# A change to a kernel

A Trainium2 kernel in raw Bass. Each change is traced through the code before it is run; then its result is given, and at the end why.

## The inputs

From the reference program:

~~~python
kernel_name = 'mk_adaln_d1_jaxref_r8_1cfd9a'
~~~

The reference program's inputs, by name, type and shape:

~~~text
L0_attn_x: float32 [4, 1024, 128]
L0_attn_Wq: float32 [128, 128]
L0_attn_bq: float32 [128]
L0_attn_Wk: float32 [128, 128]
L0_attn_bk: float32 [128]
L0_attn_Wv: float32 [128, 128]
L0_attn_bv: float32 [128]
L0_attn_Wo: float32 [128, 128]
L0_attn_bo: float32 [128]
L0_ffn_W1: float32 [8, 128, 512]
L0_ffn_b1: float32 [8, 512]
L0_ffn_W2: float32 [8, 512, 128]
L0_ffn_b2: float32 [8, 128]
L0_ffn_gate_w: float32 [128, 8]
L0_ffn_gate_b: float32 [8]
L0_ffn_temperature: float32 []
L0_c: float32 [4, 128]
L0_wmod: float32 [128, 768]
~~~

## The kernel

This version passes the check below. Parts that the changes do not touch are left out, as marked.

~~~python
from contextlib import ExitStack
import concourse.bass as bass
import numpy as np
from concourse import mybir
def adaln_block(nc, x_d, wq_d, bq_d, wk_d, bk_d, wv_d, bv_d, wo_d, bo_d,
                w1_d, b1_d, w2_d, b2_d, gw_d, gb_d, temp_d, c_d, wmod_d, out_d):
    F32, BF16, U32, F32R = mybir.dt.float32, mybir.dt.bfloat16, mybir.dt.uint32, mybir.dt.float32r
    ALU, ACT, AX = mybir.AluOpType, mybir.ActivationFunctionType, mybir.AxisListType
    ds = bass.ds
    P = 128
    B, S, D = x_d.shape
    E, _, F = w1_d.shape
    H, DK = 16, D // 16
    MOD = 6
    G = 512
    GT = G // P
    KG = S // G
    NG = B * KG
    QT = S // P
    FC = F // P
    SLOTS = 8
    ITERS = B * H // SLOTS
    AHEAD = 2
    QUAD = 4
    NPART = 3
    PAIRS = 6
    ROWS = PAIRS * DK
    SHIFT = 2 * ROWS
    NT = B * QT
    KROWS = SHIFT + NPART
    HW = 16
    OUTS = B * H // 2
    RING = 4
    PV, MISC = 6, 7
    W_LOADS = 13
    SCALE = 1.0 / float(np.sqrt(DK))
    EPS = 1e-5
    ctx = ExitStack()
    with ctx:
        def sb(name, shape, dt=F32):
            return ctx.enter_context(nc.sbuf_tensor(name, shape, dt))
        def sem(name):
            return ctx.enter_context(nc.semaphore(name))
# ... lines 44 to 46 left out
        wT = sb("wT", [P, 4, D])
        ident = sb("ident", [P, P])
        ident_b = sb("ident_b", [P, P], BF16)
        cT = sb("cT", [P, B])
        silu_t = sb("silu_t", [P, 2, B])
        siluT = sb("siluT", [P, B])
        mod_c = sb("mod_c", [P, MOD, B])
        gaB = sb("gaB", [P, B, D])
        gaboB = sb("gaboB", [P, B, D])
        gbiasB = sb("gbiasB", [P, E])
        tempB = sb("tempB", [P, 1])
        rtemp = sb("rtemp", [P, 1])
        b1c = sb("b1c", [P, E * FC])
# ... lines 60 to 69 left out
        xn = sb("xn", [P, KG, GT, D])
        hT = sb("hT", [P, KG, G])
        qf = sb("qf", [P, KG, G])
        kf = sb("kf", [P, KG, G])
        o_st = qf
        oT = kf
        y_sb = xn
        iota_e = sb("iota_e", [P, E])
        b2c = sb("b2c", [P, E])
        gb_c = sb("gb_c", [P, 3, B])
        def placed_in(stack):
            return lambda name, shape, dt=F32: stack.enter_context(nc.sbuf_tensor(name, shape, dt))
        with ExitStack() as attention_phase:
# ... lines 83 to 93 left out
            with ExitStack() as start_phase:
                ss = placed_in(start_phase)
                w_raw = ss("w_raw", [P, 4, D])
                wmod = ss("wmod", [P, MOD * D])
                silu_b = ss("silu_b", [P, B, P])
                gate_t = ss("gate_t", [P, 2, B, D])
                q_parts = ss("q_parts", [P, KG, NPART, G], BF16)
                k_parts = ss("k_parts", [P, KG, NPART, G], BF16)
                bvB = ss("bvB", [P, D])
# ... lines 103 to 108 left out
        with ExitStack() as ffn_phase:
# ... lines 110 to 113 left out
            wT_parts = sf("wT_parts", [P, NT * P], BF16)
            wts = sf("wts", [P, 4, NG * GT])
            top_if = sf("top_if", [P, 2, NG * GT])
            acc = sf("acc", [P, G])
            acc_t = sf("acc_t", [P, G])
            acc_gb = sf("acc_gb", [P, G])
            w_bc = sf("w_bc", [P, 2, G])
            out_sb = sf("out_sb", [P, GT, D])
            with ExitStack() as routing_phase:
                sr = placed_in(routing_phase)
                w_parts = sr("w_parts", [P, NT, NPART, E], BF16)
                w_rest = sr("w_rest", [P, 2, NT, E])
                hot = sr("hot", [P, 2, NG * GT, E])
                eight_v = sr("eight_v", [P, NT, 8])
                eight_i = sr("eight_i", [P, NT, 8], U32)
                logits = sr("logits", [P, NT, E])
            hid = sf("hid", [P, FC, G])
            hid_hl = sf("hid_hl", [P, 2, 2 * FC, G], F32R)
        psum = ctx.enter_context(nc.psum_tensor("psum", [P, 8 * 512], F32))
        def bank(n, k=1):
            return psum[:, n * 512:(n + k) * 512]
        q_dram = nc.dram_tensor("q_dram", (B * H, DK, NPART, S), BF16, kind="Internal").ap()
        k_dram = nc.dram_tensor("k_dram", (B * H, DK, NPART, S), BF16, kind="Internal").ap()
# ... lines 137 to 140 left out
        c_exp_done, silu_done, mod_done, mod_ready, w_transposed, wT_ready = (
            sem(n) for n in ("c_exp_done", "silu_done", "mod_done", "mod_ready", "w_transposed", "wT_ready"))
        stats_done, var_ready, rstd_ready, xn_ready, xT_ready, hT_ready = (
            sem(n) for n in ("stats_done", "var_ready", "rstd_ready", "xn_ready", "xT_ready", "hT_ready"))
# ... lines 145 to 152 left out
            sem(n) for n in ("st_ready", "exp_done", "mx_ready", "mx_free", "k_chain", "nmax_split", "nmaxT_ready", "nmaxT_evac"))
        pv_done, pv_evac, oT_ready, rsum_ready, o_done, v_staged = (
            sem(n) for n in ("pv_done", "pv_evac", "oT_ready", "rsum_ready", "o_done", "v_staged"))
        o_staged, xg_ready, ao_ready, ao_evac, y_mm, y_scaled, x2_ready = (
            sem(n) for n in ("o_staged", "xg_ready", "ao_ready", "ao_evac", "y_mm", "y_scaled", "x2_ready"))
        xn2_ready, x2T_ready, h2_ready, h2_kept, g_mm, g_evac = (
            sem(n) for n in ("xn2_ready", "x2T_ready", "h2_ready", "h2_kept", "g_mm", "g_evac"))
        g_chain, w_chain, e_exp, wexp_ready = sem("g_chain"), sem("w_chain"), sem("e_exp"), sem("wexp_ready")
        h_mm, gelu_done, y2_mm, y2_evac, acc_chain, out_ready = (
            sem(n) for n in ("h_mm", "gelu_done", "y2_mm", "y2_evac", "acc_chain", "out_ready"))
        out_stored, w12_loaded, w_split, h2_low = sem("out_stored"), sem("w12_loaded"), sem("w_split"), sem("h2_low")
        wp_ready, wpT_ready, wpT_evac, wb_mm, wb_evac, low_pool, low_dve, gated, outT_mm, sel_ready = (
            sem(n) for n in ("wp_ready", "wpT_ready", "wpT_evac", "wb_mm", "wb_evac", "low_pool", "low_dve", "gated",
                             "outT_mm", "sel_ready"))
        ws_chain = sem("ws_chain")
        qs_chain, sm_chain, fin_chain = sem("qs_chain"), sem("sm_chain"), sem("fin_chain")
        waits_apart = sem("waits_apart")
        def wait_apart(eng, semaphore, value):
            eng.wait_ge(semaphore, value)
            eng.sem_inc(waits_apart, 1)
# ... lines 173 to 176 left out
        def _(sp):
            sp.sem_inc(out_stored, 16)
            for k in range(KG):
                sp.sem_inc(q_written[k], 16)
                sp.sem_inc(k_written[k], 16)
            sp.dma_start(cT[:, :], c_d.rearrange("b d -> d b"), allow_slow_non_contiguous=True).then_inc(small_loaded, 16)
            sp.dma_start(wmod[:, :], wmod_d).then_inc(small_loaded, 16)
            for half in range(2):
                part = slice(half * NG // 2, (half + 1) * NG // 2)
                sp.dma_start(x_sb[:, part, :, :], x_v[part].rearrange("g p t d -> p g (t d)"))\
                  .then_inc(x_loaded[half], 16)
            for n, w in enumerate((wq_d, wk_d, wv_d, wo_d)):
                sp.dma_start(w_raw[:, n, :], w).then_inc(w_loaded, 16)
# ... lines 190 to 197 left out
            def store_parts(g):
                b, k = g // KG, g % KG
                for split, parts, dram, written in ((q_split, q_parts, q_dram, q_written),
                                                    (k_split, k_parts, k_dram, k_written)):
                    sp.wait_ge(split, 2 + g + 1)
                    rows = dram[b * H:(b + 1) * H, :, :, k * G:(k + 1) * G]
                    sp.dma_start(rows.rearrange("h d n t -> (h d) n t"), parts[:, k, :, :]).then_inc(written[k], 16)
            STACK = [(0, 3, 0), (3, 2, 1), (5, 1, 2)]
            def load_q(i, s):
                r = (s % 2) * ROWS
                for at, n, _ in STACK:
                    src = q_dram[ds(i * SLOTS + s, 1), :, 0:n, :].rearrange("a d n t -> (a d) n t")
                    sp.dma_start(q_stack[r + at * DK:r + (at + n) * DK, s, :], src).then_inc(q_loaded[s], 16)
            def load_k(i, s):
                r = (s % 2) * ROWS
                for at, n, part in STACK:
                    src = k_dram[ds(i * SLOTS + s, 1), :, part:part + 1, :].rearrange("a d n t -> (a d) n t")
                    sp.dma_start(k_stack[r + at * DK:r + (at + n) * DK, s // 2, :],
                                 src.broadcast_to([DK, n, S])).then_inc(k_loaded[s // 2], 16)
# ... lines 217 to 232 left out
            def store_shift(m_count, s):
                sp.wait_ge(nmaxT_evac, 1 + m_count)
                sp.dma_start(q_stack[SHIFT:KROWS, s, :], nmaxT[:, s, :]).then_inc(shift_loaded[s], 16)
# ... lines 236 to 264 left out
        def _(pool):
# ... lines 266 to 269 left out
            def link(ins):
                chain[0] += 1
                ins.then_inc(pool_chain, 1)
                pool.wait_ge(pool_chain, chain[0])
# ... lines 274 to 294 left out
            def rstd_of(count):
                pool.wait_ge(var_ready, count)
                link(nc.gpsimd.tensor_scalar(vareps[:, :], var[:, 3, :], EPS, None, ALU.add))
                for part in (slice(0, KG * GT), slice(KG * GT, NT)):
                    nc.gpsimd.tensor_tensor(rstd[:, part], vareps[:, part], mhalf[:, part],
                                            ALU.pow).then_inc(rstd_ready, 1)
# ... lines 301 to 312 left out
            def stage_v(i, quad, pv_count):
                wait_apart(pool, pv_done, pv_count)
                W = QUAD * QT * DK
                v_v = v_all[:, ds(i * 2 * W + quad * W, W)].rearrange("p (s a k d) -> p a s k d", a=2, k=QT, d=DK)
                for a in range(2):
                    ins = nc.gpsimd.tensor_copy(v_stage[:, quad * QUAD + a:(quad + 1) * QUAD:2, :, a * HW:a * HW + DK],
                                                v_v[:, a, :, :, :])
                ins.then_inc(v_staged, 1)
# ... lines 321 to 363 left out
            HALF_OUTS = H // 2
# ... lines 365 to 394 left out
        def _(act):
# ... lines 396 to 414 left out
            def modulate(g, k, b):
                wait_apart(act, xT_ready, 2 + g + 1)
                nc.scalar.activation(hT[:, k, :], bank(k), ACT.Identity,
                                     bias=mod_c[:, 0, ds(b, 1)], scale=mod_c[:, 1, ds(b, 1)]).then_inc(hT_ready, 1)
            def project(g, k, b):
                for mm_done, split, written, full, parts, src, bias, evac in (
                        (q_mm, q_split, q_written, qf, q_parts, 2, bq, q_evac),
                        (k_mm, k_split, k_written, kf, k_parts, 4, bk, k_evac)):
                    act.wait_ge(mm_done, g + 1)
                    act.wait_ge(split, g + 1)
                    nc.scalar.activation(full[:, k, :], bank(src + k), ACT.Identity, bias=bias[:, :])
                    act.wait_ge(written[k], (b + 1) * 16)
                    nc.scalar.activation(parts[:, k, 0, :], bank(src + k), ACT.Identity,
                                         bias=bias[:, :]).then_inc(evac, 1)
# ... lines 429 to 437 left out
            def evac_shift(m, s):
                act.wait_ge(nmaxT_ready, m + 1)
                nc.scalar.activation(nmaxT[:, s, :], bank(MISC)[0:NPART * QT, 0:P // 2].bitcast(BF16),
                                     ACT.Copy).then_inc(nmaxT_evac, 1)
            def evac_pv(n, s):
                act.wait_ge(pv_done, RING + QT * n)
                nc.scalar.activation(pv_sb[:, s // 2 % 2, :], bank(PV), ACT.Copy).then_inc(pv_evac, 1)
            for m in range(AHEAD - 1):
                evac_shift(m, m)
            def attention(i, first=False, last=False):
                for s in range(SLOTS):
                    n = SLOTS * i + s
                    for kt in range(QT):
                        act.wait_ge(pv_done, QT * n + kt + 1)
                        for half in range(2):
                            if kt == 1 and half == 1 and s % 2 == 0 and not (first and s == 0):
                                evac_pv(n, (s - 2) % SLOTS)
                            if kt == 3 and half == 1 and (not last or s <= SLOTS - AHEAD):
                                evac_shift(n + AHEAD - 1, (s + AHEAD - 1) % SLOTS)
                            act.wait_ge(st_ready, 16 * n + 2 * kt + half + 1)
                            nc.scalar.activation(probs[:, kt % RING, half * 512:(half + 1) * 512], bank(half),
                                                 ACT.Exp, scale=SCALE).then_inc(exp_done, 1)
                if last:
                    evac_pv(SLOTS * i + SLOTS, SLOTS - 2)
# ... lines 462 to 465 left out
            with act.Fori(0, B) as b:
                for k in range(KG):
                    g = b * KG + k
                    act.wait_ge(ao_ready, KG + g + 1)
                    nc.scalar.activation(oT[:, k, :], bank(k), ACT.Copy).then_inc(ao_evac, 1)
            with act.Fori(0, B) as b:
                for k in range(KG):
# ... lines 473 to 476 left out
                                         bias=mod_c[:, 3, ds(b, 1)], scale=mod_c[:, 4, ds(b, 1)])
                    nc.scalar.activation(h2[:, 0, ds(g * G, G)], bank(4 + k), ACT.Identity,
                                         bias=mod_c[:, 3, ds(b, 1)], scale=mod_c[:, 4, ds(b, 1)]).then_inc(h2_ready, 1)
            act.wait_ge(w_chain, 1)
            nc.scalar.activation(wts[:, 1, :], wts[:, 0, :], ACT.Exp).then_inc(e_exp, 1)
            act.wait_ge(sel_ready, 1)
            for n in range(NT // 8):
                act.wait_ge(wpT_ready, n + 1)
                nc.scalar.activation(wT_parts[0:NPART * E, n * 8 * P:(n + 1) * 8 * P], bank(4 + n)[0:NPART * E, :].bitcast(BF16),
                                     ACT.Copy).then_inc(wpT_evac, 1)
            def experts(g, first=False):
                for e in range(E):
                    unit = g * E + e
                    for fc in range(FC):
                        n, u = e * FC + fc, (e % 2) * FC + fc
                        act.wait_ge(h_mm, g * E * FC + n + 1)
                        if fc == 0:
                            act.wait_ge(y2_mm, unit + 1)
                        if fc < FC - 1:
                            act.wait_ge(low_pool, unit * (FC - 1) + fc + 1)
                        else:
                            act.wait_ge(low_dve, unit + 1)
                        nc.scalar.activation(hid[:, fc, :], bank(n % 4), ACT.Gelu, bias=b1c[:, n:n + 1])
                        nc.scalar.activation(hid_hl[:, 0, u, :], bank(n % 4), ACT.Gelu,
                                             bias=b1c[:, n:n + 1]).then_inc(gelu_done, 1)
                    act.wait_ge(wb_mm, unit + 1)
                    act.wait_ge(y2_evac, unit + 1)
                    nc.scalar.activation(w_bc[:, e % 2, :], bank(6), ACT.Copy).then_inc(wb_evac, 1)
                    if e == 1 and not first:
                        gate(g - 1)
            def gate(g):
                wait_apart(act, y2_evac, 2 + (g + 1) * E)
                nc.scalar.activation(acc_gb[:, :], acc[:, :], ACT.Copy,
                                     scale=gb_c[:, 0, ds(g // KG, 1)]).then_inc(gated, 1)
            experts(0, first=True)
            with act.Fori(1, NG) as g:
                experts(g)
            gate(NG - 1)
        @block.vector
        def _(dve):
# ... lines 517 to 522 left out
            dve.sem_inc(low_dve, 1)
            dve.sem_inc(out_ready, 1)
            dve.sem_inc(g_evac, 2)
            dve.sem_inc(y_scaled, 2)
            chain = [0]
            def link(ins):
                chain[0] += 1
                ins.then_inc(dve_chain, 1)
                dve.wait_ge(dve_chain, chain[0])
            for e in range(E):
                last = nc.vector.memset(iota_e[:, e:e + 1], float(e))
            def silu_and_gates():
                dve.wait_ge(c_exp_done, 1)
                link(nc.vector.tensor_scalar(silu_t[:, 1, :], silu_t[:, 0, :], 1.0, None, ALU.add))
                link(nc.vector.reciprocal(silu_t[:, 0, :], silu_t[:, 1, :]))
                link(nc.vector.tensor_tensor(siluT[:, :], cT[:, :], silu_t[:, 0, :], ALU.mult))
                for b in range(B):
                    last = nc.vector.tensor_copy(silu_b[:, b, :], siluT[:, b:b + 1].broadcast_to([P, P]))
                last.then_inc(silu_done, 1)
                dve.wait_ge(mod_done, 1)
                modp = bank(2)[:, 0:MOD * B].rearrange("p (m b) -> p m b", b=B)
                link(nc.vector.tensor_copy(mod_c[:, :, :], modp))
                for m in (1, 4):
                    last = nc.vector.tensor_scalar(mod_c[:, m, :], mod_c[:, m, :], 1.0, None, ALU.add)
                link(last)
                for src, t0, t1, dst in (
                        (bank(3), gate_t[:, 0, :, :].rearrange("p b d -> p (b d)"),
                         gate_t[:, 1, :, :].rearrange("p b d -> p (b d)"), gaB[:, :, :].rearrange("p b d -> p (b d)")),
                        (mod_c[:, 5, :], gb_c[:, 1, :], gb_c[:, 2, :], gb_c[:, 0, :])):
                    link(nc.vector.tensor_scalar(t0, src, 0.0, 2.0, ALU.is_ge, ALU.mult))
                    link(nc.vector.tensor_scalar(t1, src, -1.0, None, ALU.mult))
                    link(nc.vector.tensor_tensor(t1, src, t1, ALU.max))
                    link(nc.vector.tensor_scalar(t1, t1, 0.25, None, ALU.max))
                    link(nc.vector.scalar_tensor_tensor(dst, t0, -1.0, t1, ALU.add, ALU.mult))
            def rows(g, t):
                return x_sb[:, ds(g, 1), t, :].rearrange("p a d -> p (a d)")
            def row_stats(g):
                for t in range(GT):
                    ins = nc.vector.bn_stats(stats[:, ds(g * GT + t, 1), :].rearrange("p a n -> p (a n)"), rows(g, t))
                return ins
            def row_moments():
                m0, v0, m1, v1 = (stats[:, :, n] for n in (1, 2, 4, 5))
                link(nc.vector.tensor_tensor(mean[:, :], m0, m1, ALU.add))
                link(nc.vector.tensor_tensor(var[:, 0, :], m0, m1, ALU.subtract))
                link(nc.vector.tensor_tensor(var[:, 1, :], v0, v1, ALU.add))
                link(nc.vector.tensor_tensor(var[:, 2, :], var[:, 0, :], var[:, 0, :], ALU.mult))
                link(nc.vector.tensor_scalar(var[:, 0, :], var[:, 2, :], 0.25, None, ALU.mult))
                nc.vector.scalar_tensor_tensor(var[:, 3, :], var[:, 1, :], 1.0 / D, var[:, 0, :],
                                               ALU.mult, ALU.add).then_inc(var_ready, 1)
                link(nc.vector.tensor_scalar(mean[:, :], mean[:, :], 0.5, None, ALU.mult))
            def normalise_rows(g, k, done, transposed):
                dve.wait_ge(transposed, g + 1)
                for t in range(GT):
                    one = [a[:, ds(g * GT + t, 1)] for a in (mean, rstd)]
                    ins = nc.vector.tensor_scalar(xn[:, k, t, :], rows(g, t), one[0], one[1], ALU.subtract, ALU.mult)
                ins.then_inc(done, 1)
            silu_and_gates()
            for half in range(2):
                dve.wait_ge(x_loaded[half], 16)
                with dve.Fori(half * NG // 2, (half + 1) * NG // 2) as g:
                    row_stats(g).then_inc(stats_done, 1)
            dve.wait_ge(stats_done, NG)
            row_moments()
            dve.wait_ge(w_loaded, W_LOADS * 16)
            for b in range(B):
                last = nc.vector.tensor_tensor(gaboB[:, b, :], gaB[:, b, :], boB[:, :], ALU.mult)
            nc.vector.reciprocal(rtemp[:, :], tempB[:, :]).then_inc(mod_ready, 1)
            dve.wait_ge(rstd_ready, 1)
            HQ = H * QT * DK
            def split_qv(g, k, b):
# ... lines 593 to 602 left out
                part = [q_parts[:, k, n, :] for n in range(NPART)]
                nc.vector.tensor_tensor(qf[:, k, :], qf[:, k, :], part[0], ALU.subtract).then_inc(qs_chain, 1)
                dve.wait_ge(qs_chain, g * 2 + 1)
                nc.vector.tensor_copy(part[1], qf[:, k, :]).then_inc(qs_chain, 1)
                dve.wait_ge(qs_chain, g * 2 + 2)
                nc.vector.tensor_tensor(part[2], qf[:, k, :], part[1], ALU.subtract).then_inc(q_split, 1)
            def qkv_rows(g, k):
                normalise_rows(g, k, xn_ready, xT_ready)
# ... lines 611 to 619 left out
            def reduce_max(m, s, qt):
                dve.wait_ge(mx_ready, QT * m + qt + 1)
                nc.vector.tensor_reduce(nmax[:, s, qt:qt + 1], bank(2 + 2 * (qt % 2), 2), AX.X, ALU.max,
                                        negate=True).then_inc(mx_free, 1)
            def row_sums(m, s):
                dve.wait_ge(oT_ready, m + 1)
                o_ps = bank(MISC)[:, 0:GT * 4 * HW].rearrange("p (x e) -> p x e", e=HW)
                nc.vector.reciprocal(rsum[:, s // 2 % 2, :], o_ps[:, :, DK]).then_inc(rsum_ready, 1)
            def normalise(m, s):
                dve.wait_ge(rsum_ready, m + 1)
                o_ps = bank(MISC)[:, 0:GT * 4 * HW].rearrange("p (x e) -> p x e", e=HW)
                nc.vector.tensor_tensor(
                    o_all[:, ds(m, 1), :, :, :].rearrange("p o t k (a d) -> p (o t k a) d", a=2),
                    o_ps[:, :, 0:DK],
                    rsum[:, s // 2 % 2, :].rearrange("p (x a) -> p x a", a=1).broadcast_to([P, 4 * GT, DK]),
                    ALU.mult).then_inc(o_done, 1)
            for m in range(AHEAD):
                for qt in range(QT):
                    reduce_max(m, m, qt)
            def attention(i, first=False, last=False):
                for s in range(SLOTS):
                    for kt in range(QT):
# ... lines 642 to 656 left out
            with dve.Fori(0, B) as b:
                for k in range(KG):
                    g = b * KG + k
                    dve.wait_ge(y_mm, g + 1)
                    for t in range(GT):
                        last = nc.vector.tensor_tensor(y_sb[:, k, t, :], bank(2 + k)[:, t * D:(t + 1) * D],
                                                       gaB[:, ds(b, 1), :].rearrange("p a d -> p (a d)"), ALU.mult)
                    last.then_inc(y_scaled, 1)
                    dve.wait_ge(y_scaled, 2 + g + 1)
                    dve.wait_ge(xg_ready, g + 1)
                    xg = x_sb[:, ds(g, 1), :, :].rearrange("p a t d -> p (a t d)")
                    nc.vector.tensor_tensor(xg, y_sb[:, k, :, :].rearrange("p t d -> p (t d)"), xg,
                                            ALU.add).then_inc(x2_ready, 1)
                    wait_apart(dve, x2_ready, g + 1)
                    row_stats(g).then_inc(stats_done, 1)
            dve.wait_ge(stats_done, 2 * NG)
            row_moments()
            dve.wait_ge(rstd_ready, 3)
            def h2_rows(g, k):
                normalise_rows(g, k, xn2_ready, x2T_ready)
            def router(g, k):
                dve.wait_ge(g_mm, g + 1)
                nc.vector.tensor_tensor(logits[:, ds(g * GT, GT), :],
                                        bank(6 + k)[:, 0:GT * E].rearrange("p (t e) -> p t e", e=E),
                                        gbiasB[:, :].rearrange("p (a e) -> p a e", a=1).broadcast_to([P, GT, E]),
                                        ALU.add).then_inc(g_evac, 1)
            h2_rows(0, 0)
            h2_rows(1, 1)
# ... lines 685 to 700 left out
            for n in range(2):
                last = nc.vector.tensor_copy(top_if[:, n, :], eight_i[:, :, n])
            link(last)
            nc.vector.tensor_tensor(wts[:, 0, :], eight_v[:, :, 1], eight_v[:, :, 0], ALU.subtract).then_inc(w_chain, 1)
            dve.wait_ge(e_exp, 1)
            link(nc.vector.tensor_scalar(wts[:, 2, :], wts[:, 1, :], 1.0, None, ALU.add))
            link(nc.vector.reciprocal(wts[:, 3, :], wts[:, 2, :]))
            link(nc.vector.tensor_tensor(wts[:, 2, :], wts[:, 1, :], wts[:, 3, :], ALU.mult))
            def each(a):
                return a.rearrange("p (t a) -> p t a", a=1).broadcast_to([P, NT, E])
# ... lines 711 to 720 left out
            for n in range(NPART):
                ins = nc.vector.tensor_copy(w_parts[:, :, n, :], rest[n])
                if n < NPART - 1:
                    link(ins)
                    link(nc.vector.tensor_tensor(rest[n + 1], rest[n], w_parts[:, :, n, :], ALU.subtract))
            ins.then_inc(wp_ready, 1)
            def combine(g, e):
                unit = g * E + e
                dve.wait_ge(y2_mm, 2 + unit + 1)
                dve.wait_ge(wb_evac, 1 + unit + 1)
                if e == 0:
                    dve.wait_ge(gated, g + 1)
                    nc.vector.scalar_tensor_tensor(acc[:, :], bank(4 + e % 2), b2c[:, e:e + 1], w_bc[:, e % 2, :],
                                                   ALU.add, ALU.mult).then_inc(y2_evac, 1)
                else:
                    nc.vector.scalar_tensor_tensor(acc_t[:, :], bank(4 + e % 2), b2c[:, e:e + 1], w_bc[:, e % 2, :],
                                                   ALU.add, ALU.mult).then_inc(acc_chain, 1)
                    dve.wait_ge(acc_chain, g * (E - 1) + e)
                    dve.wait_ge(y2_evac, 2 + unit)
                    nc.vector.tensor_tensor(acc[:, :], acc[:, :], acc_t[:, :], ALU.add).then_inc(y2_evac, 1)
            def finish(g):
                dve.wait_ge(outT_mm, g + 1)
                dve.wait_ge(out_stored, (g + 1) * 16)
                nc.vector.tensor_tensor(out_sb[:, :, :].rearrange("p t d -> p (t d)"), bank(7),
                                        x_sb[:, ds(g, 1), :, :].rearrange("p a t d -> p (a t d)"),
                                        ALU.add).then_inc(out_ready, 1)
            def experts(g, first=False):
                for e in range(E):
                    unit = g * E + e
                    if not (first and e == 0):
                        combine(g if e else g - 1, (e - 1) % E)
                    dve.wait_ge(gelu_done, 4 + (unit + 1) * FC)
                    u = (e % 2) * FC + FC - 1
                    nc.vector.tensor_tensor(hid_hl[:, 1, u, :], hid[:, FC - 1, :], hid_hl[:, 0, u, :].bitcast(F32),
                                            ALU.subtract).then_inc(low_dve, 1)
                    if e == 3 and not first:
                        finish(g - 1)
            experts(0, first=True)
            with dve.Fori(1, NG) as g:
                experts(g)
            combine(NG - 1, E - 1)
            finish(NG - 1)
        @block.tensor
        def _(pe):
# ... lines 765 to 780 left out
            nc.tensor.transpose(bank(1)[:, 0:E * FC], b1_raw[:, :], ident[0:E * FC, 0:E * FC])
            nc.tensor.transpose(bank(1)[:, E * FC:E * FC + E], b2_raw[:, :], ident[0:E, 0:E]).then_inc(w_transposed, 1)
            pe.wait_ge(wT_ready, 3)
            pe.wait_ge(mod_ready, 1)
            def transpose_rows(g, k, base, ready, read, done):
                pe.wait_ge(ready, g + 1)
                pe.wait_ge(read, g + 1)
                for t in range(GT):
                    ins = nc.tensor.transpose(bank(base + k)[:, t * P:(t + 1) * P], xn[:, k, t, :], ident[:, :])
                ins.then_inc(done, 1)
            def qkv(g, k):
                pe.wait_ge(hT_ready, 2 + g + 1)
                pe.wait_ge(q_evac, g + 1)
                mm(bank(2 + k), wT[:, 0, :], hT[:, k, :], start=True, stop=True).then_inc(q_mm, 1)
                pe.wait_ge(k_evac, g + 1)
                mm(bank(4 + k), wT[:, 1, :], hT[:, k, :], start=True, stop=True).then_inc(k_mm, 1)
                pe.wait_ge(v_evac, g + 1)
                for t in range(GT):
                    ins = mm(bank(6 + k)[:, t * D:(t + 1) * D], hT[:, k, t * P:(t + 1) * P], wT[:, 2, :],
                             start=True, stop=True)
                ins.then_inc(v_mm, 1)
            def x_rows(g, k):
                transpose_rows(g, k, 0, xn_ready, hT_ready, xT_ready)
# ... lines 804 to 815 left out
            def scores_for_max(i, s, m, qt, halves=(0, 1)):
                if qt == 0 and 0 in halves:
                    pe.wait_ge(q_loaded[s], 3 * 16 * (i + 1))
                    pe.wait_ge(k_loaded[s // 2], 2 * 3 * 16 * (i + 1))
                if 0 in halves:
                    pe.wait_ge(mx_free, QT * m + qt + 1)
                for half in halves:
                    last = mm(bank(2 + 2 * (qt % 2) + half), q_stack[0:SHIFT, s, qt * P:(qt + 1) * P],
                              k_stack[0:SHIFT, s // 2, half * 512:(half + 1) * 512], start=True, stop=True)
                if 1 in halves:
                    last.then_inc(mx_ready, 1)
            def scores(i, s, kt, half):
                n = SLOTS * i + s
                if kt == 0 and half == 0:
                    pe.wait_ge(shift_loaded[s], 16 * (i + 1))
                pe.wait_ge(exp_done, 16 * n + 2 * kt + half + 1)
                mm(bank(half), k_stack[0:KROWS, s // 2, kt * P:(kt + 1) * P],
                   q_stack[0:KROWS, s, half * 512:(half + 1) * 512], start=True, stop=True).then_inc(st_ready, 1)
            def transpose_shift(m, s, o_count):
                pe.wait_ge(nmax_split, m + 1)
                pe.wait_ge(o_done, 1 + o_count)
                pe.wait_ge(nmaxT_evac, 1 + m)
                nc.tensor.transpose(bank(MISC)[0:NPART * QT, 0:P // 2].bitcast(BF16),
                                    nmax_p[:, s, :, :].rearrange("p n t -> p (n t)"), ident_b[:, :])\
                  .then_inc(nmaxT_ready, 1)
            def transpose_out(m, s, shift_count):
                pe.wait_ge(pv_evac, 1 + m + 1)
                pe.wait_ge(nmaxT_evac, 1 + shift_count)
                pe.wait_ge(o_done, 1 + m)
                for t in range(GT):
                    last = mm(bank(MISC)[:, t * 4 * HW:(t + 1) * 4 * HW], pv_sb[:, s // 2 % 2, t * P:(t + 1) * P],
                              to_rows[:, :, :].rearrange("p h e -> p (h e)"), start=True, stop=True)
                last.then_inc(oT_ready, 1)
# ... lines 849 to 871 left out
                    def ahead(qt, *halves):
                        if not last or s < SLOTS - AHEAD:
                            scores_for_max(i + (s + AHEAD) // SLOTS, (s + AHEAD) % SLOTS, n + AHEAD, qt, halves)
# ... lines 875 to 900 left out
            with pe.Fori(0, B) as b:
                for k in range(KG):
                    g = b * KG + k
                    pe.wait_ge(o_staged, g + 1)
                    pe.wait_ge(ao_evac, g + 1)
                    for t in range(GT):
                        last = nc.tensor.transpose(bank(k)[:, t * P:(t + 1) * P], o_st[:, k, t * D:(t + 1) * D],
                                                   ident[:, :])
                    last.then_inc(ao_ready, 1)
                    pe.wait_ge(ao_evac, 2 + g + 1)
                    pe.wait_ge(y_scaled, g + 1)
                    for t in range(GT):
                        last = mm(bank(2 + k)[:, t * D:(t + 1) * D], oT[:, k, t * P:(t + 1) * P], wT[:, 3, :],
                                  start=True, stop=True)
                    last.then_inc(y_mm, 1)
            def h2_rows(g, k):
                transpose_rows(g, k, 4, xn2_ready, h2_ready, x2T_ready)
            def router(g, k):
                pe.wait_ge(h2_ready, 2 + g + 1)
                pe.wait_ge(g_evac, g + 1)
                for t in range(GT):
                    ins = mm(bank(6 + k)[:, t * E:(t + 1) * E], hT[:, k, t * P:(t + 1) * P], gate_w[:, :],
                             start=True, stop=True)
                ins.then_inc(g_mm, 1)
# ... lines 925 to 933 left out
            pe.wait_ge(g_evac, 2 + NG)
            pe.wait_ge(h2_low, KG + NG)
            pe.wait_ge(w_split, 1 + E)
            pe.wait_ge(wp_ready, 1)
            for n in range(NT):
                ins = nc.tensor.transpose(
                    bank(4 + n // 8)[0:NPART * E, (n % 8) * P // 2:(n % 8 + 1) * P // 2].bitcast(BF16),
                    w_parts[:, n, :, :].rearrange("p n e -> p (n e)"), ident_b[:, :])
                if n % 8 == 7:
                    ins.then_inc(wpT_ready, 1)
            pe.wait_ge(wpT_evac, NT // 8)
            pe.wait_ge(sel_ready, 1)
            PASSES = ((0, 0), (1, 0), (0, 1))
            def up(g, e):
                unit = g * E + e
                for fc in range(FC):
                    n = e * FC + fc
                    pe.wait_ge(gelu_done, g * E * FC + n + 1)
                    for j, (a, b) in enumerate(PASSES):
                        ins = mm(bank(n % 4), w1[:, a, e, fc * P:(fc + 1) * P], h2[:, b, ds(g * G, G)],
                                 start=j == 0, stop=j == 2)
                    ins.then_inc(h_mm, 1)
                pe.wait_ge(wb_evac, unit + 1)
                mm(bank(6), sel[:, e, :], wT_parts[:, ds(g * G, G)], start=True, stop=True).then_inc(wb_mm, 1)
            def down(g, e):
                unit = g * E + e
                pe.wait_ge(y2_evac, unit + 1)
                for fc in range(FC):
                    pe.wait_ge(gelu_done, 4 + unit * FC + fc + 1)
                    if fc < FC - 1:
                        pe.wait_ge(low_pool, (FC - 1) * (unit + 1) + fc + 1)
                    else:
                        pe.wait_ge(low_dve, 1 + unit + 1)
                    for j, (a, b) in enumerate(PASSES):
                        ins = mm(bank(4 + e % 2), w2[:, a, e, fc * P:(fc + 1) * P],
                                 hid_hl[:, b, (e % 2) * FC + fc, :], start=fc + j == 0, stop=fc == FC - 1 and j == 2)
                ins.then_inc(y2_mm, 1)
            def rows_again(g):
                pe.wait_ge(gated, 1 + g + 1)
                pe.wait_ge(out_ready, g + 1)
                for t in range(GT):
                    ins = nc.tensor.transpose(bank(7)[:, t * P:(t + 1) * P], acc_gb[:, t * P:(t + 1) * P], ident[:, :])
                ins.then_inc(outT_mm, 1)
            def experts(g, first=False):
                for e in range(E):
                    up(g, e)
                    if not (first and e == 0):
                        down(g if e else g - 1, (e - 1) % E)
                    if e == 2 and not first:
                        rows_again(g - 1)
            experts(0, first=True)
            with pe.Fori(1, NG) as g:
                experts(g)
            down(NG - 1, E - 1)
            rows_again(NG - 1)
_INS = ["L0_attn_x", "L0_attn_Wq", "L0_attn_bq", "L0_attn_Wk", "L0_attn_bk", "L0_attn_Wv", "L0_attn_bv",
        "L0_attn_Wo", "L0_attn_bo", "L0_ffn_W1", "L0_ffn_b1", "L0_ffn_W2", "L0_ffn_b2", "L0_ffn_gate_w",
        "L0_ffn_gate_b", "L0_ffn_temperature", "L0_c", "L0_wmod"]
def kernel(**inputs):
# ... lines 993 to 998 left out
    for name in _INS:
# ... lines 1000 to 1003 left out
        args.append(nc.dram_tensor(f"in_{name}", a.shape, _mybir.dt.from_np(a.dtype), kind="ExternalInput").ap())
    shape = inputs["L0_attn_x"].shape
    out = nc.dram_tensor("out_0", shape, _mybir.dt.float32, kind="ExternalOutput").ap()
# ... lines 1007 to 1010 left out
~~~

## The check

Each version is built for the chip and then run in the instruction-level simulator with its race detector on. The run must end, and the outputs must be finite and agree with the reference within bounds. A version can fail by a data race, a semaphore race, a deadlock, NaN or inf, wrong values, a read of memory that it has not written, or a refusal by the build. The simulator fills memory that was never written with NaN and refuses most reads of bytes that still belong to an earlier tile.

## Change 1, to the kernel above

~~~diff
--- before.py
+++ after.py
@@ -51,7 +51,7 @@
         silu_t = sb("silu_t", [P, 2, B])
         siluT = sb("siluT", [P, B])
         mod_c = sb("mod_c", [P, MOD, B])
-        gaB = sb("gaB", [P, B, D])
+        wo_ga = sb("wo_ga", [P, B, D])
         gaboB = sb("gaboB", [P, B, D])
         gbiasB = sb("gbiasB", [P, E])
         tempB = sb("tempB", [P, 1])
@@ -73,7 +73,6 @@
         kf = sb("kf", [P, KG, G])
         o_st = qf
         oT = kf
-        y_sb = xn
         iota_e = sb("iota_e", [P, E])
         b2c = sb("b2c", [P, E])
         gb_c = sb("gb_c", [P, 3, B])
@@ -96,6 +95,7 @@
                 w_raw = ss("w_raw", [P, 4, D])
                 wmod = ss("wmod", [P, MOD * D])
                 silu_b = ss("silu_b", [P, B, P])
+                gaB = ss("gaB", [P, B, D])
                 gate_t = ss("gate_t", [P, 2, B, D])
                 q_parts = ss("q_parts", [P, KG, NPART, G], BF16)
                 k_parts = ss("k_parts", [P, KG, NPART, G], BF16)
@@ -153,8 +153,8 @@
             sem(n) for n in ("st_ready", "exp_done", "mx_ready", "mx_free", "k_chain", "nmax_split", "nmaxT_ready", "nmaxT_evac"))
         pv_done, pv_evac, oT_ready, rsum_ready, o_done, v_staged = (
             sem(n) for n in ("pv_done", "pv_evac", "oT_ready", "rsum_ready", "o_done", "v_staged"))
-        o_staged, xg_ready, ao_ready, ao_evac, y_mm, y_scaled, x2_ready = (
-            sem(n) for n in ("o_staged", "xg_ready", "ao_ready", "ao_evac", "y_mm", "y_scaled", "x2_ready"))
+        o_staged, xg_ready, ao_ready, ao_evac, y_mm, x2_ready = (
+            sem(n) for n in ("o_staged", "xg_ready", "ao_ready", "ao_evac", "y_mm", "x2_ready"))
         xn2_ready, x2T_ready, h2_ready, h2_kept, g_mm, g_evac = (
             sem(n) for n in ("xn2_ready", "x2T_ready", "h2_ready", "h2_kept", "g_mm", "g_evac"))
         g_chain, w_chain, e_exp, wexp_ready = sem("g_chain"), sem("w_chain"), sem("e_exp"), sem("wexp_ready")
@@ -477,38 +477,49 @@
                                          bias=mod_c[:, 3, ds(b, 1)], scale=mod_c[:, 4, ds(b, 1)])
                     nc.scalar.activation(h2[:, 0, ds(g * G, G)], bank(4 + k), ACT.Identity,
                                          bias=mod_c[:, 3, ds(b, 1)], scale=mod_c[:, 4, ds(b, 1)]).then_inc(h2_ready, 1)
-            act.wait_ge(w_chain, 1)
-            nc.scalar.activation(wts[:, 1, :], wts[:, 0, :], ACT.Exp).then_inc(e_exp, 1)
-            act.wait_ge(sel_ready, 1)
-            for n in range(NT // 8):
-                act.wait_ge(wpT_ready, n + 1)
-                nc.scalar.activation(wT_parts[0:NPART * E, n * 8 * P:(n + 1) * 8 * P], bank(4 + n)[0:NPART * E, :].bitcast(BF16),
-                                     ACT.Copy).then_inc(wpT_evac, 1)
-            def experts(g, first=False):
+            def hidden(g, e):
+                unit = g * E + e
+                for fc in range(FC):
+                    n, u = e * FC + fc, (e % 2) * FC + fc
+                    act.wait_ge(h_mm, g * E * FC + n + 1)
+                    if fc == 0:
+                        act.wait_ge(y2_mm, unit + 1)
+                    if fc < FC - 1:
+                        act.wait_ge(low_pool, unit * (FC - 1) + fc + 1)
+                    else:
+                        act.wait_ge(low_dve, unit + 1)
+                    nc.scalar.activation(hid[:, fc, :], bank(n % 4), ACT.Gelu, bias=b1c[:, n:n + 1])
+                    nc.scalar.activation(hid_hl[:, 0, u, :], bank(n % 4), ACT.Gelu,
+                                         bias=b1c[:, n:n + 1]).then_inc(gelu_done, 1)
+            def weights_out(g, e):
+                unit = g * E + e
+                act.wait_ge(wb_mm, unit + 1)
+                act.wait_ge(y2_evac, unit + 1)
+                nc.scalar.activation(w_bc[:, e % 2, :], bank(6), ACT.Copy).then_inc(wb_evac, 1)
+            def experts(g):
                 for e in range(E):
-                    unit = g * E + e
-                    for fc in range(FC):
-                        n, u = e * FC + fc, (e % 2) * FC + fc
-                        act.wait_ge(h_mm, g * E * FC + n + 1)
-                        if fc == 0:
-                            act.wait_ge(y2_mm, unit + 1)
-                        if fc < FC - 1:
-                            act.wait_ge(low_pool, unit * (FC - 1) + fc + 1)
-                        else:
-                            act.wait_ge(low_dve, unit + 1)
-                        nc.scalar.activation(hid[:, fc, :], bank(n % 4), ACT.Gelu, bias=b1c[:, n:n + 1])
-                        nc.scalar.activation(hid_hl[:, 0, u, :], bank(n % 4), ACT.Gelu,
-                                             bias=b1c[:, n:n + 1]).then_inc(gelu_done, 1)
-                    act.wait_ge(wb_mm, unit + 1)
-                    act.wait_ge(y2_evac, unit + 1)
-                    nc.scalar.activation(w_bc[:, e % 2, :], bank(6), ACT.Copy).then_inc(wb_evac, 1)
-                    if e == 1 and not first:
+                    hidden(g, e)
+                    weights_out(g, e)
+                    if e == 1:
                         gate(g - 1)
             def gate(g):
                 wait_apart(act, y2_evac, 2 + (g + 1) * E)
                 nc.scalar.activation(acc_gb[:, :], acc[:, :], ACT.Copy,
                                      scale=gb_c[:, 0, ds(g // KG, 1)]).then_inc(gated, 1)
-            experts(0, first=True)
+            hidden(0, 0)
+            act.wait_ge(w_chain, 1)
+            nc.scalar.activation(wts[:, 1, :], wts[:, 0, :], ACT.Exp).then_inc(e_exp, 1)
+            hidden(0, 1)
+            act.wait_ge(sel_ready, 1)
+            for n in range(NT // 8):
+                act.wait_ge(wpT_ready, n + 1)
+                nc.scalar.activation(wT_parts[0:NPART * E, n * 8 * P:(n + 1) * 8 * P], bank(6 + n % 2)[0:NPART * E, :].bitcast(BF16),
+                                     ACT.Copy).then_inc(wpT_evac, 1)
+            weights_out(0, 0)
+            weights_out(0, 1)
+            for e in range(2, E):
+                hidden(0, e)
+                weights_out(0, e)
             with act.Fori(1, NG) as g:
                 experts(g)
             gate(NG - 1)
@@ -523,7 +534,7 @@
             dve.sem_inc(low_dve, 1)
             dve.sem_inc(out_ready, 1)
             dve.sem_inc(g_evac, 2)
-            dve.sem_inc(y_scaled, 2)
+            dve.sem_inc(x2_ready, 2)
             chain = [0]
             def link(ins):
                 chain[0] += 1
@@ -579,13 +590,17 @@
             silu_and_gates()
             for half in range(2):
                 dve.wait_ge(x_loaded[half], 16)
-                with dve.Fori(half * NG // 2, (half + 1) * NG // 2) as g:
-                    row_stats(g).then_inc(stats_done, 1)
+                with dve.Fori(half * B // 2, (half + 1) * B // 2) as b:
+                    for k in range(KG):
+                        ins = row_stats(b * KG + k)
+                    ins.then_inc(stats_done, KG)
             dve.wait_ge(stats_done, NG)
             row_moments()
             dve.wait_ge(w_loaded, W_LOADS * 16)
+            dve.wait_ge(wT_ready, 1)
             for b in range(B):
                 last = nc.vector.tensor_tensor(gaboB[:, b, :], gaB[:, b, :], boB[:, :], ALU.mult)
+                last = nc.vector.tensor_tensor(wo_ga[:, b, :], gaB[:, b, :], wT[:, 3, :], ALU.mult)
             nc.vector.reciprocal(rtemp[:, :], tempB[:, :]).then_inc(mod_ready, 1)
             dve.wait_ge(rstd_ready, 1)
             HQ = H * QT * DK
@@ -658,16 +673,10 @@
                 for k in range(KG):
                     g = b * KG + k
                     dve.wait_ge(y_mm, g + 1)
-                    for t in range(GT):
-                        last = nc.vector.tensor_tensor(y_sb[:, k, t, :], bank(2 + k)[:, t * D:(t + 1) * D],
-                                                       gaB[:, ds(b, 1), :].rearrange("p a d -> p (a d)"), ALU.mult)
-                    last.then_inc(y_scaled, 1)
-                    dve.wait_ge(y_scaled, 2 + g + 1)
                     dve.wait_ge(xg_ready, g + 1)
                     xg = x_sb[:, ds(g, 1), :, :].rearrange("p a t d -> p (a t d)")
-                    nc.vector.tensor_tensor(xg, y_sb[:, k, :, :].rearrange("p t d -> p (t d)"), xg,
-                                            ALU.add).then_inc(x2_ready, 1)
-                    wait_apart(dve, x2_ready, g + 1)
+                    nc.vector.tensor_tensor(xg, bank(2 + k), xg, ALU.add).then_inc(x2_ready, 1)
+                    wait_apart(dve, x2_ready, 2 + g + 1)
                     row_stats(g).then_inc(stats_done, 1)
             dve.wait_ge(stats_done, 2 * NG)
             row_moments()
@@ -701,7 +710,13 @@
             for n in range(2):
                 last = nc.vector.tensor_copy(top_if[:, n, :], eight_i[:, :, n])
             link(last)
+            def low_part(g, e):
+                dve.wait_ge(gelu_done, 4 + (g * E + e + 1) * FC)
+                u = (e % 2) * FC + FC - 1
+                nc.vector.tensor_tensor(hid_hl[:, 1, u, :], hid[:, FC - 1, :], hid_hl[:, 0, u, :].bitcast(F32),
+                                        ALU.subtract).then_inc(low_dve, 1)
             nc.vector.tensor_tensor(wts[:, 0, :], eight_v[:, :, 1], eight_v[:, :, 0], ALU.subtract).then_inc(w_chain, 1)
+            low_part(0, 0)
             dve.wait_ge(e_exp, 1)
             link(nc.vector.tensor_scalar(wts[:, 2, :], wts[:, 1, :], 1.0, None, ALU.add))
             link(nc.vector.reciprocal(wts[:, 3, :], wts[:, 2, :]))
@@ -744,18 +759,16 @@
                 nc.vector.tensor_tensor(out_sb[:, :, :].rearrange("p t d -> p (t d)"), bank(7),
                                         x_sb[:, ds(g, 1), :, :].rearrange("p a t d -> p (a t d)"),
                                         ALU.add).then_inc(out_ready, 1)
-            def experts(g, first=False):
-                for e in range(E):
-                    unit = g * E + e
-                    if not (first and e == 0):
-                        combine(g if e else g - 1, (e - 1) % E)
-                    dve.wait_ge(gelu_done, 4 + (unit + 1) * FC)
-                    u = (e % 2) * FC + FC - 1
-                    nc.vector.tensor_tensor(hid_hl[:, 1, u, :], hid[:, FC - 1, :], hid_hl[:, 0, u, :].bitcast(F32),
-                                            ALU.subtract).then_inc(low_dve, 1)
-                    if e == 3 and not first:
+            def experts(g, start=0):
+                for e in range(start, E):
+                    if e == 2 and start:
+                        combine(0, 0)
+                    combine(g if e else g - 1, (e - 1) % E)
+                    low_part(g, e)
+                    if e == 3 and not start:
                         finish(g - 1)
-            experts(0, first=True)
+            low_part(0, 1)
+            experts(0, start=2)
             with dve.Fori(1, NG) as g:
                 experts(g)
             combine(NG - 1, E - 1)
@@ -908,9 +921,10 @@
                                                    ident[:, :])
                     last.then_inc(ao_ready, 1)
                     pe.wait_ge(ao_evac, 2 + g + 1)
-                    pe.wait_ge(y_scaled, g + 1)
+                    pe.wait_ge(x2_ready, g + 1)
                     for t in range(GT):
-                        last = mm(bank(2 + k)[:, t * D:(t + 1) * D], oT[:, k, t * P:(t + 1) * P], wT[:, 3, :],
+                        last = mm(bank(2 + k)[:, t * D:(t + 1) * D], oT[:, k, t * P:(t + 1) * P],
+                                  wo_ga[:, ds(b, 1), :].rearrange("p a d -> p (a d)"),
                                   start=True, stop=True)
                     last.then_inc(y_mm, 1)
             def h2_rows(g, k):
@@ -934,18 +948,8 @@
             pe.wait_ge(g_evac, 2 + NG)
             pe.wait_ge(h2_low, KG + NG)
             pe.wait_ge(w_split, 1 + E)
-            pe.wait_ge(wp_ready, 1)
-            for n in range(NT):
-                ins = nc.tensor.transpose(
-                    bank(4 + n // 8)[0:NPART * E, (n % 8) * P // 2:(n % 8 + 1) * P // 2].bitcast(BF16),
-                    w_parts[:, n, :, :].rearrange("p n e -> p (n e)"), ident_b[:, :])
-                if n % 8 == 7:
-                    ins.then_inc(wpT_ready, 1)
-            pe.wait_ge(wpT_evac, NT // 8)
-            pe.wait_ge(sel_ready, 1)
             PASSES = ((0, 0), (1, 0), (0, 1))
             def up(g, e):
-                unit = g * E + e
                 for fc in range(FC):
                     n = e * FC + fc
                     pe.wait_ge(gelu_done, g * E * FC + n + 1)
@@ -953,7 +957,8 @@
                         ins = mm(bank(n % 4), w1[:, a, e, fc * P:(fc + 1) * P], h2[:, b, ds(g * G, G)],
                                  start=j == 0, stop=j == 2)
                     ins.then_inc(h_mm, 1)
-                pe.wait_ge(wb_evac, unit + 1)
+            def weigh(g, e):
+                pe.wait_ge(wb_evac, g * E + e + 1)
                 mm(bank(6), sel[:, e, :], wT_parts[:, ds(g * G, G)], start=True, stop=True).then_inc(wb_mm, 1)
             def down(g, e):
                 unit = g * E + e
@@ -974,14 +979,30 @@
                 for t in range(GT):
                     ins = nc.tensor.transpose(bank(7)[:, t * P:(t + 1) * P], acc_gb[:, t * P:(t + 1) * P], ident[:, :])
                 ins.then_inc(outT_mm, 1)
-            def experts(g, first=False):
-                for e in range(E):
+            def experts(g, start=0):
+                for e in range(start, E):
                     up(g, e)
-                    if not (first and e == 0):
-                        down(g if e else g - 1, (e - 1) % E)
-                    if e == 2 and not first:
+                    weigh(g, e)
+                    down(g if e else g - 1, (e - 1) % E)
+                    if e == 2 and not start:
                         rows_again(g - 1)
-            experts(0, first=True)
+            up(0, 0)
+            up(0, 1)
+            down(0, 0)
+            pe.wait_ge(wp_ready, 1)
+            pe.wait_ge(sel_ready, 1)
+            for n in range(NT):
+                if n % 8 == 0 and n >= 16:
+                    pe.wait_ge(wpT_evac, n // 8 - 1)
+                ins = nc.tensor.transpose(
+                    bank(6 + n // 8 % 2)[0:NPART * E, (n % 8) * P // 2:(n % 8 + 1) * P // 2].bitcast(BF16),
+                    w_parts[:, n, :, :].rearrange("p n e -> p (n e)"), ident_b[:, :])
+                if n % 8 == 7:
+                    ins.then_inc(wpT_ready, 1)
+            pe.wait_ge(wpT_evac, NT // 8)
+            weigh(0, 0)
+            weigh(0, 1)
+            experts(0, start=2)
             with pe.Fori(1, NG) as g:
                 experts(g)
             down(NG - 1, E - 1)
~~~

### Trace

1. Hunks in order.
 - `gaB` leaves the long-lived buffers; `wo_ga` [P, B, D] replaces it; the name `y_sb` goes.
 - `gaB` becomes a `start_phase` buffer.
 - Semaphore `y_scaled` is dropped.
 - ACT: `hidden(0, 0)` runs before the router exponential and `hidden(0, 1)` before the weight-transpose copies, which now read banks 6 and 7. It touches `hid`, `hid_hl`, `gelu_done`, `w_chain`, `e_exp`, `wpT_evac`.
 - DVE: `x2_ready` starts at 2; the first statistics increment `stats_done` by `KG`; `wT_ready` is waited for and `wo_ga` written; the projection is added straight from bank 2+k; `low_part(0, 0)` moves ahead of `e_exp`, and `low_part(0, 1)` follows `wp_ready`.
 - PE: the projection uses `wo_ga`; `up(0, 0)`, `up(0, 1)`, `down(0, 0)` precede the `w_parts` transposes; `weigh` is split from `up`.

2. `gaB` and `wo_ga`. `gaB` is written in `silu_and_gates` with `link` after each operation, and read for `gaboB` and `wo_ga` before the increment of `mod_ready`. The later read by the projection now names `wo_ga`. Column scaling gives (o·Wo)·ga = o·(Wo·ga), since `gaB` varies along the output column. The algebra holds.

3. Does `dve.wait_ge(wT_ready, 1)` cover `wT[:, 3, :]`? PE waits for `wT_ready` 3 before using the weights, so there are three parts. The increments are in omitted lines, so which part the first covers is undecided. This is left open and carries no weight.

4. `stats_done`. For half 0, b runs 0..B/2-1, each trip adds KG, and both halves sum to B·KG = NG. The later wait for 2·NG is met by one increment per g. The count agrees.

5. Projection. With KG = 2, PE for g=0 waits `x2_ready` 1 and g=1 waits 2, both met by the initial 2; g=2 waits 3, reached when DVE has added g=0 out of the same bank 2. DVE waits `y_mm` g+1 before reading and `x2_ready` 2+g+1 before the row statistics. One PSUM input and one SBUF input on VectorE are within the PSUM rule of the Trainium skill's page "PSUM — Partial Sum Buffer". The bank reuse is closed.

6. Does the new order deadlock? PE `up(0, 0)` needs `gelu_done` 1..4, met by the initial 4. ACT `hidden(0, 0)` needs `low_dve` 1 and `low_pool` up to 3, the initial credits implied by the counts. ACT then waits `w_chain`, incremented by DVE before `low_part(0, 0)`. `low_part(0, 0)` waits `gelu_done` 8, reached after `hidden(0, 0)`. DVE then waits `e_exp`, issued by ACT without needing `hidden(0, 1)`. `hidden(0, 1)` needs `low_dve` 2, already made. `down(0, 0)` waits `low_dve` 2 and `low_pool` 4..6. No cycle appears in the printed lines; the Pool order is omitted.

7. `weigh(0, 0)` waits `wb_evac` 1, and `weigh(0, 1)` waits 2, made by `weights_out(0, 0)`, which ACT issues after the copies. `weights_out(0, 1)` waits `y2_evac` 2, the initial value. `combine(0, 0)` waits `y2_mm` 3 and `wb_evac` 2. Chunks n=0 and n=1 of the transposes use banks 6 and 7, chunk 2 reuses bank 6 after `wpT_evac` 1, and chunk 3 reuses bank 7 after 2. `weigh(0, 0)` enters bank 6 only after all copies. These counts agree.

8. Moving `hidden(0, 0)` forward removes what ACT waited for before its first write of `hid`: `wait_ge(w_chain, 1)`, `wait_ge(sel_ready, 1)` and the `wpT_ready` waits. PE likewise loses `wp_ready`, `wpT_evac` and `sel_ready` ahead of `up(0, 0)`. What did those waits protect? In the allocation, `w_parts`, `w_rest`, `hot`, `eight_v`, `eight_i`, `logits` are placed inside `with ExitStack() as routing_phase:`, and `hid = sf("hid", ...)` and `hid_hl = sf("hid_hl", ...)` are placed after that stack closes. The diff has no hunk there. The freed space is therefore what `hid` and `hid_hl` occupy.

9. Sizes for B=4 (the old code used banks 4..3+B, so B is at most 4) and E=8, taken as an example, with NT=32 and FC=4:
 - `w_parts` 32·3·8·2 = 1536 bytes, at 0..1536.
 - `w_rest` 2048, to 3584; `hot` 2048, to 5632.
 - `eight_v`, `eight_i`, `logits` 1024 each, to 8704.
 - `hid` 4·512·4 = 8192, at 0..8192; `hid_hl` from 8192.

 So `hid[:, 0, :]` (0..2048) covers `w_parts` and the head of `w_rest`. Other values of E move the bounds, but `w_parts` and `hid` still begin together.

10. Is there an ordering between the two uses? Unit 0: ACT writes `hid[:, fc, :]` after `h_mm`, with no wait on the DVE reads of `eight_v` and `eight_i` that end with `w_chain`; that wait comes after `hidden(0, 0)`. PE's `g_evac` wait covers the writes of `logits` in `router` but not its later readers. So the top-two values can be overwritten while DVE reads them.

11. Could timing or another line close it for `w_parts`? After `e_exp`, DVE writes `w_parts[:, :, n, :]` and `rest[n + 1]`. ACT, having issued the exponential, enters `hidden(0, 1)`; its fc=0 write of `hid[:, 0, :]` waits `h_mm` 5, `y2_mm` 2 and `low_pool` 4. None of these depends on DVE's routing chain in printed lines. Its `low_dve` 2 wait comes only at fc=3 and was incremented before that chain. Both engines then write the same bytes unordered.

12. PE's read of `w_parts` is worse. It follows `wp_ready`, while `down(0, 0)` ahead of it depends only on unit 0's low parts. ACT's `hidden(0, 1)` does not wait for the transposes: `wpT_evac` comes from ACT itself, after `hidden(0, 1)`. Pool's low-part read of `hid[:, 0..2, :]` for unit 0 also has no printed order against DVE's new `w_parts` writes, since DVE waits for no `low_pool`. The Trainium skill's page "Trainium Architecture — The Big Picture" states that engines run in parallel and synchronise only through semaphores, so nothing else supplies the order.

13. Weighing. The `wT_ready` value is undecided, and the counts in steps 4 to 7 close. The overlap of `hid` with the routing buffers stands: ACT's writes against DVE's reads and writes and PE's read have no semaphore path. Wrong or NaN weights could follow, but the race detector should meet the unordered accesses first. The forecast is a data race in SBUF between the early expert activations and the routing buffers.

Verdict before the run: it fails with a data race (chance of passing: 4 in 100).

### Result

The version failed with a data race.

~~~text
RaceCondition: Single-core race (core 0)
WRITE(hid_hl) without proper synchronization with prior op READ(logits) which is DVE instruction #857, but this WRITE is only synchronized with DVE instructions through #827.
Prior Instruction I-5294 : DVE Max out=[dt.float32@eight_v_set+224:[[256, 128], [1, 8]]] in=[dt.float32@logits_set+224:[[256, 128], [1, 8]]] 
Current Instruction I-3187 : ACT Activation out=[dt.float32r@hid_hl_set:[[8192, 128], [1, 512]]] in=[dt.float32@psum_set:[[4096, 128], [1, 512]], dt.float32@b1c_set:[[32, 128], [1, 1]], 1, 0] func=ActivationFunctionType.Gelu  update:S[gelu_done]++1
~~~

## Trying a fix

Steps 8 to 10 found this overlap. By step 9's offsets, ACT's I-3187 WRITE of `hid_hl`, starting at byte 8192, meets `logits` +224 elements, byte 8576, still READ by DVE Max I-5294, #857; ACT is ordered only through DVE #827.

~~~diff
--- before.py
+++ after.py
@@ -115,9 +115,6 @@
             wts = sf("wts", [P, 4, NG * GT])
             top_if = sf("top_if", [P, 2, NG * GT])
-            acc = sf("acc", [P, G])
-            acc_t = sf("acc_t", [P, G])
-            acc_gb = sf("acc_gb", [P, G])
-            w_bc = sf("w_bc", [P, 2, G])
-            out_sb = sf("out_sb", [P, GT, D])
+            hid = sf("hid", [P, FC, G])
+            hid_hl = sf("hid_hl", [P, 2, 2 * FC, G], F32R)
             with ExitStack() as routing_phase:
                 sr = placed_in(routing_phase)
@@ -128,6 +125,9 @@
                 eight_i = sr("eight_i", [P, NT, 8], U32)
                 logits = sr("logits", [P, NT, E])
-            hid = sf("hid", [P, FC, G])
-            hid_hl = sf("hid_hl", [P, 2, 2 * FC, G], F32R)
+            acc = sf("acc", [P, G])
+            acc_t = sf("acc_t", [P, G])
+            acc_gb = sf("acc_gb", [P, G])
+            w_bc = sf("w_bc", [P, 2, G])
+            out_sb = sf("out_sb", [P, GT, D])
         psum = ctx.enter_context(nc.psum_tensor("psum", [P, 8 * 512], F32))
         def bank(n, k=1):
~~~

`hid` and `hid_hl` no longer share bytes with routing. The 12288 bytes of `acc` to `out_sb` reuse its 8704; their first write, `w_bc`, follows `sel_ready`, all `wpT_ready` waits and `wb_mm` 1, and `combine(0, 0)` follows `wb_evac` 2. The peak stays 53248 bytes after `top_if`. Shifted addresses against attention buffers and the left-out Pool order remain risks, as does a hidden second fault, but a pass is likelier. Chance of passing: 82 in 100.

The patched version passed the check.

The run confirms that the overlap was the reported fault and that no further one shows in the simulator; the patched version was not run on a chip. The patch cures it: addresses move, no wait is added, and the early expert work stays. The span stays at 53248 bytes, so no space is given up. The two hunks are one move and were not tested apart. The forecast leaves attention addresses and the Pool order open, as left-out lines require.

## Why change 1 failed

The rule is in the code: a buffer placed after `routing_phase` closes takes that stack's bytes, so a write to the shared bytes must be ordered after the last access to the routing buffer that held them. In the earlier kernel ACT's waits on `w_chain`, `sel_ready` and `wpT_ready` came before its first write of `hid` and `hid_hl`. Change 1 puts `hidden(0, 0)` ahead of all three and `hidden(0, 1)` ahead of the last two.

A chip would be exposed too (not run): the Trainium skill's overview page says engines synchronise only through semaphores, so the top-two search could read Gelu outputs.

The trace in hindsight. The forecast before the run was right. Steps 8 to 10 decided it. Step 9 took its sizes as an example, and its bounds put the end of `logits` inside `hid_hl`, a pair the trace did not write out. Steps 11 and 12 name further pairs on `w_parts` that no run reported; the patched version lacks them, because `hid` no longer shares those bytes. Step 12's Pool remark and step 6's Pool order rest on left-out lines. Step 3's doubt about `wT_ready` is settled as far as the simulator goes, since the patched version keeps that wait and passes.

To carry over. When work is moved ahead of semaphore waits, check whether its output buffers were allocated over a closed stack's buffers, and whether the waits now passed over were what ordered the last reads and writes of those bytes.
